# A change to a kernel

A Trainium2 kernel in raw Bass. Each change is traced through the code before it is run; then its result is given, and at the end why.

## The inputs

The reference program's inputs, by name, type and shape:

~~~text
x: float32 [2, 1024, 256]
ctx_1024: float32 [2, 77, 256]
L0_xattn_w_q: float32 [256, 256]
L0_xattn_w_k: float32 [256, 256]
L0_xattn_w_v: float32 [256, 256]
L0_xattn_w_o: float32 [256, 256]
L0_ffn_gate_w: float32 [8, 256]
L0_ffn_w1: float32 [8, 256, 256]
L0_ffn_w2: float32 [8, 256, 256]
L0_ffn_w3: float32 [8, 256, 256]
L0_ffn_sw1: float32 [256, 256]
L0_ffn_sw2: float32 [256, 256]
L0_ffn_sw3: float32 [256, 256]
L0_ffn_expert_bias: float32 [8]
~~~

## The kernel

This version passes the check below. Parts that the changes do not touch are left out, as marked.

~~~python
import numpy as np
import concourse.bass as bass
from concourse import mybir
F32 = mybir.dt.float32
F32R = mybir.dt.float32r
BF16 = mybir.dt.bfloat16
I32 = mybir.dt.int32
U32 = mybir.dt.uint32
ALU = mybir.AluOpType
ACT = mybir.ActivationFunctionType
AXX = mybir.AxisListType.X
P = 128
BATCH, SEQ, DIM = 2, 1024, 256
KEYS, HEADS = 77, 16
HD = DIM // HEADS
TOKENS = BATCH * SEQ
TILES = TOKENS // P
TILES_PER_BATCH = SEQ // P
KT = DIM // P
EXPERTS, TOPK = 8, 2
EPS = 1e-5
BANK = 512
HEADS_PER_BANK = 4
BANK_COLS = HEADS_PER_BANK * KEYS
HALF_COLS = HEADS * KEYS // 2
CHUNKS = -(-HEADS * KEYS // P)
WHOLE_CHUNKS, CHUNK_REST = divmod(HEADS * KEYS, P)
PCOLS = CHUNKS * P
VHEADS = 3
VN = CHUNKS * VHEADS
VW = VHEADS * HD
HV = HD + 1
VALUE_SPLIT = 8
SPLIT_FROM, SPLIT_PARTS = 2, (3, 3, 3, 3, 3, 2, 2, 2, 2, 2, 2)
SCATTERS = {7: (0,), 8: (1,), 9: (2,), 10: (3,), 11: (4,), 12: (5,), 13: (6,), 14: (7,), 15: (8,)}
SHARED_SPLIT = {9: (0,), 10: (1,), 13: (2,), 14: (3,)}
SPLIT_BESIDE = {2: 6, 3: 7, 13: 8, 17: 9, 21: 10, 25: 11, 44: 12, 45: 13, 46: 14, 47: 15}
HOME = (2, 3, 0, 1, 4, 5, 2, 3, 4, 5, 2, 3, 1, 0, 4, 5)
UP = 2 * DIM
EW = KT * UP + KT * DIM
REGION = TOKENS + P
EXPERT, SCORE, ID_EVEN, ID_ODD = DIM, DIM + 2, DIM + 4, DIM + 5
ROW = DIM + 6
ROW_BUFS = 8
LIST_BUFS = 4
RESULTS = TOPK * TOKENS
TILES_B = TOPK * TOKENS // P + EXPERTS - 1
PART = 512
PARTS = (EXPERTS + 1) * EW // PART
PART_ORDER = tuple(range(EXPERTS * EW // PART, PARTS)) + tuple(range(EXPERTS * EW // PART))
SHARED_PARTS = EW // PART
STAGES = 4
PIECE = 256
GROUPS = tuple((t, 2) for t in range(0, TILES, 2))
EARLY = 8
ITEMS = TILES + TILES_B
LAST_EXPERT = EARLY + TILES_B - 1
SUM_GROUPS = tuple((t, 2) for t in range(0, TILES, 2))
SUMS_BESIDE = {
# ... lines 60 to 63 left out
LOWER_AT = {g: 2 * n + k for n, sums in SUMS_BESIDE.items() for k, (lower, g) in enumerate(sums) if lower}
HIGHER_ORDER = tuple(g for sums in SUMS_BESIDE.values() for lower, g in sums if not lower)
OUTS = len(SUM_GROUPS) + 1
LOGIT_COL, COUNT_COL = DIM, DIM + 32
RANK_COL, PEAK_COL = DIM, DIM
TABLE_LINKS, ROW_LINK = 18, 16
SPREAD_WITH = 4
PADS_WITH = 3 * STAGES
FAR, NO_EXPERT = float(EXPERTS * REGION + P), 100.0
ROUNDING = float(P << 23)
ROUNDING_2 = float(2 * P << 23)
WARM_UP = 7
TURNED_BANK = (0, 2, 3)
def head_base(c):
    return min(P * c // KEYS, HEADS - VHEADS)
def group_ending(t):
    for g, (first, n) in enumerate(GROUPS):
        if first + n - 1 == t:
            return g
    return None
CHOICE, MASKS, PLACES = 4, 5, 5
def group_of(t):
    return max(g for g, (first, _) in enumerate(GROUPS) if first <= t)
def shared_tile(n):
    if n < EARLY:
        return n
    return n - TILES_B if n > LAST_EXPERT else None
def item_of(t):
    return t if t < EARLY else t + TILES_B
def split_beside(n):
    return SPLIT_BESIDE.get(n)
def need(eng, semaphore, value):
    if value > 0:
        eng.wait_ge(semaphore, value)
def live(t):
    return 0 <= t < TILES
def parts_at(i):
    if not 0 <= i - SPLIT_FROM < len(SPLIT_PARTS):
        return []
    done = sum(SPLIT_PARTS[:i - SPLIT_FROM])
    return list(range(done, done + SPLIT_PARTS[i - SPLIT_FROM]))
def cols(n, width=DIM):
    return bass.ds(n * width, width)
def v3(t, a):
    return t.rearrange("p (a b) -> p a b", a=a)
def tiles_of(tokens):
    return [tokens[b * SEQ:(b + 1) * SEQ, :].rearrange("(p t) d -> p t d", p=P) for b in range(BATCH)]
def rows_of(tokens, t, n):
    u = t % TILES_PER_BATCH
    return tiles_of(tokens)[t // TILES_PER_BATCH][:, u:u + n, :]
def layer_kernel(nc, x, xt, ctxt, wqt, wkt, wvt, wot, gatet, bias, wffn, out):
    def sb(name, n, dt=F32):
        return nc.alloc_sbuf_tensor(name, [P, n], dt)
    lists = nc.dram_tensor("lists", [EXPERTS * REGION + P, ROW], F32, kind="Internal").ap()
    results = nc.dram_tensor("results", [RESULTS + 2 * P, DIM], F32, kind="Internal").ap()
    resid = sb("resid", TILES * DIM)
    value_rows = nc.dram_tensor("value_rows", [BATCH, HEADS * KEYS, HD], F32, kind="Internal").ap()
    x_t = x2_t = sb("x_t", TILES * DIM)
    rows = sb("rows", ROW_BUFS * ROW)
    wk, wv = rows[:, 0:KT * DIM], rows[:, KT * DIM:2 * KT * DIM]
    early = 2 * KT * DIM
    ctx_t = rows[:, early:early + KT * BATCH * KEYS]
    early += KT * BATCH * KEYS
    k_raw_hi = rows[:, early:early + 2 * BATCH * KEYS].bitcast(F32R)
# ... lines 128 to 152 left out
    pad_rows = sb("pad_rows", ROW)
    ids = sb("ids", TILES)
# ... lines 155 to 164 left out
    probs, probs_t = sb("probs", PCOLS), sb("probs_t", PCOLS)
# ... lines 166 to 168 left out
    chosen, ranks2, dest_f = (sb(n, 4 * TOPK) for n in ("chosen", "ranks2", "dest_f"))
    mask = sb("mask", TILES * EXPERTS, BF16)
    mask_sum = sb("mask_sum", (len(GROUPS) + 1) * EXPERTS, BF16)
    dest = sb("dest", TILES * TOPK, I32)
    rounded, padded, end_row = (sb(n, EXPERTS) for n in ("rounded", "padded", "end_row"))
    passed, passed_n = sb("passed", EXPERTS), sb("passed_n", EXPERTS)
    expert_p, before_p, row_f, row_0 = (sb(n, 1) for n in ("expert_p", "before_p", "row_f", "row_0"))
    spare, limit, blocked, region_e = (sb(n, EXPERTS) for n in ("spare", "limit", "blocked", "region_e"))
    limit_p, twice_p = sb("limit_p", 1), sb("twice_p", 1)
    lower_f, lower_i = sb("lower_f", 2), sb("lower_i", 2, I32)
    column_i, row_i = sb("column_i", 1, I32), sb("row_i", 1, I32)
    tile_d, dump = sb("tile_d", 2 * TILES_B, BF16), sb("dump", TILES_B + 1)
    x2_hi, x2_lo = sb("x2_hi", 2 * DIM, F32R), sb("x2_lo", 2 * DIM, F32R)
    homes = [[v[:, a:a + DIM] for v in pair] for pair, a in (
        ((x2_hi, x2_lo), 0), ((x2_hi, x2_lo), DIM), ((k_hi, k_lo), 0), ((k_hi, k_lo), DIM),
        ((k_hi, k_lo), 2 * BANK_COLS), ((k_hi, k_lo), 2 * BANK_COLS + DIM))]
    shared_hi, shared_lo = ([homes[home][half] for home in HOME] for half in range(2))
    act_s, hid = sb("act_s", DIM), sb("hid", 2 * DIM)
    h_hi, h_lo = sb("h_hi", DIM, F32R), sb("h_lo", DIM, F32R)
    v_raw = hid[0:KEYS, 0:BATCH * DIM]
    v_rows = v_rows0[:, :], act_s[:, 0:CHUNKS * HD]
    is_mine, shares = sb("is_mine", TOPK), sb("shares", TOPK)
    share, place = sb("share", TILES_B), sb("place", TILES_B, I32)
    list_rows = probs[:, 0:LIST_BUFS * ROW]
    y_rows = probs_t[:, 0:2 * DIM]
    expert_f, twice, no_place = (probs_t[:, 2 * DIM + n * TILES_B:2 * DIM + (n + 1) * TILES_B] for n in range(3))
    lower_tiles, higher_tiles = (v3(w_hi[:, cols(n, TILES * DIM)].bitcast(F32), TILES) for n in range(TOPK))
    psum = nc.alloc_psum_tensor("psum", [P, 8 * BANK], F32)
    bank = [psum[:, n * BANK:(n + 1) * BANK] for n in range(8)]
    o_b, q_b, a_b, r_b = bank[4:8]
    hidden_b, ht_b, y_b = (bank[1], bank[0]), bank[3], bank[2]
    score_view = (psum[:, 0:4 * BANK].rearrange("p (g c) -> p g c", g=4)[:, :, 0:BANK_COLS]
                  .rearrange("p g (h k) -> p g h k", k=KEYS))
    s = {name: nc.alloc_semaphore(name) for name in (
        "x0_in x1_in x2_in x3_in xt0_in xt1_in xt2_in xt3_in ctx_in wk_in wq_in wv_in wo_in gate_in bias_in "
        "w_in0 w_in1 w_in2 w_in3 split_hi split_lo "
        "filled masked pads_done k_ps k_high k_low k_masked head_rows v_ps v_out v_stored v_in0 v_in1 v_done "
        "mean_ps centred "
        "ln1_step rstd1_done q_ps q_high q_low s_ps maxed peak_ps peak_out shifted exped pt_ps pt_out "
        "pv_ps inv_done normed at_ps at_out o_ps x1_done ln2_step rstd2_done xn2_done "
        "t2_ps t2_out gate_ps tanh_g route_step rank_ps rank_read place_step dest_done "
        "scat0 scat1 scat2 scat3 scat4 scat5 scat6 scat7 counts_ps dumps table_step expert_ps pad_out "
        "x2_high x2_low b_in0 b_in1 b_in2 b_in3 b_t_ps b_x_high b_x_low b_h_ps b_silu b_hid b_ht_ps b_h_high b_h_low b_y_ps "
        "b_added b_y b_mine b_share b_meta b_out0 b_out1 lower_step lower_in0 lower_in1 lower_sum "
        "c_in0 c_in1 c_in2 c_in3 c_in4 c_in5 c_in6 c_in7 c_sum c_out").split()}
    w_in, scat = [s[f"w_in{n}"] for n in range(STAGES)], [s[f"scat{n}"] for n in range(ROW_BUFS)]
    b_in, b_out = [s[f"b_in{n}"] for n in range(LIST_BUFS)], [s["b_out0"], s["b_out1"]]
    c_in, lower_in = [s[f"c_in{n}"] for n in range(len(SUM_GROUPS))], [s["lower_in0"], s["lower_in1"]]
    links_of = [2 + 2 * n + 7 for _, n in GROUPS]
    links_before = [sum(links_of[:g]) for g in range(len(GROUPS))]
    with nc.Block() as block:
        @block.sync
        def _(sp):
            x_tiles = tiles_of(x)
            resid_tiles = v3(resid[:, :], TILES)
            xt_tiles, turned = xt.rearrange("p (t d) -> p t d", d=DIM), v3(x_t[:, :], TILES)
# ... lines 225 to 236 left out
                             value_rows[b, WHOLE_CHUNKS * P:, :]).then_inc(s[f"v_in{b}"], 16)
            sp.dma_start(turned[:, 3:9, :], xt_tiles[:, 3:9, :]).then_inc(s["xt2_in"], 16)
            sp.dma_start(wo[:, :], wot).then_inc(s["wo_in"], 16)
            sp.dma_start(resid_tiles[:, 3:TILES_PER_BATCH, :], x_tiles[0][:, 3:, :]).then_inc(s["x2_in"], 16)
            for n, part in enumerate(PART_ORDER):
                if n == STAGES:
                    sp.dma_start(turned[:, 9:, :], xt_tiles[:, 9:, :]).then_inc(s["xt3_in"], 16)
                    sp.dma_start(resid_tiles[:, TILES_PER_BATCH:, :], x_tiles[1]).then_inc(s["x3_in"], 16)
                if n == PADS_WITH:
                    sp.wait_ge(s["pads_done"], 4)
                    first_rows = lists[0:EXPERTS * REGION, :].rearrange("(e r) c -> r e c", e=EXPERTS)[0:P]
                    sp.dma_start(first_rows, pad_rows[:, :].unsqueeze(1)
                                 .to_broadcast([P, EXPERTS, ROW])).then_inc(s["pad_out"], 16)
                    sp.dma_start(lists[EXPERTS * REGION:, :], pad_rows[:, :]).then_inc(s["pad_out"], 16)
                need(sp, s["split_lo"], (n - STAGES + 1) * (PART // PIECE))
                sp.dma_start(w_stage[:, cols(n % STAGES, PART)],
                             wffn[:, cols(part, PART)]).then_inc(w_in[n % STAGES], 16)
            sp.wait_ge(s["table_step"], ROW_LINK)
            for n in range(ROW_BUFS):
                sp.wait_ge(scat[n], 16 * TOPK * (TILES // ROW_BUFS))
            for j in range(TILES_B):
                row = sp.value_load(row_i[j:j + 1, 0:1], min_val=0, max_val=EXPERTS * REGION)
                need(sp, s["b_t_ps"], j - LIST_BUFS + 1)
                need(sp, s["b_meta"], j - LIST_BUFS + 1)
                sp.dma_start(list_rows[:, cols(j % LIST_BUFS, ROW)],
                             lists[bass.ds(row, P), :]).then_inc(b_in[j % LIST_BUFS], 16)
            sp.wait_ge(s["lower_step"], 3)
            scattered_before = [sp.value_load(lower_i[0:1, par:par + 1], min_val=8 * (TOKENS // P),
                                              max_val=16 * ((TILES_B + 1) // 2)) for par in range(2)]
            sp.wait_ge(b_out[0], scattered_before[0])
            sp.wait_ge(b_out[1], scattered_before[1])
            for b in range(BATCH):
                t = b * TILES_PER_BATCH
                sp.dma_start(lower_tiles[:, t:t + TILES_PER_BATCH, :],
                             rows_of(results[0:TOKENS, :], t, TILES_PER_BATCH)).then_inc(lower_in[b], 16)
            for par in range(2):
                sp.wait_ge(b_out[par], 16 * ((TILES_B + 1 - par) // 2))
            for n, (t, tiles) in enumerate(SUM_GROUPS):
                sp.dma_start(higher_tiles[:, t:t + tiles, :],
                             rows_of(results[TOKENS:RESULTS, :], t, tiles)).then_inc(c_in[n], 16)
            last = len(SUM_GROUPS) - 1
            for n, g in enumerate(HIGHER_ORDER):
                t, tiles = SUM_GROUPS[g]
                if g == last:
                    tiles = 1
                    sp.wait_ge(s["b_added"], t + 1)
                else:
                    sp.wait_ge(s["c_sum"], n + 1)
                sp.dma_start(rows_of(out, t, tiles), resid_tiles[:, t:t + tiles, :]).then_inc(s["c_out"], 16)
            sp.wait_ge(s["b_added"], TILES)
            sp.dma_start(rows_of(out, TILES - 1, 1), resid_tiles[:, TILES - 1:, :]).then_inc(s["c_out"], 16)
            sp.wait_ge(s["c_out"], 16 * OUTS)
        @block.gpsimd
        def _(pool):
            fills = ((ident, 0.0), (head_of, 1.0), (mean_of, 1.0 / DIM), (val_mask, 1.0), (upper, 1.0), (ones, 1.0),
                     (silu_table, 0.0), (ones_e, 1.0), (minus_half, -0.5), (row_max, 0.0), (v_rows0, 0.0), (act_s, 0.0))
            for t, value in fills:
                pool.memset(t[:, :], value).then_inc(s["filled"], 1)
            pool.memset(probs[:, HEADS * KEYS:PCOLS], 0.0).then_inc(s["filled"], 1)
            for t, pitch, n, per_partition in ((iota_e, 1, EXPERTS, 0), (first_row, 0, 1, P)):
                pool.iota(t[:, :], pattern=[[pitch, n]], base=0, channel_multiplier=per_partition,
# ... lines 298 to 301 left out
            pool.iota(region_e[:, :], pattern=[[REGION, EXPERTS]], base=0, channel_multiplier=0,
                      allow_small_or_imprecise_dtypes=True).then_inc(s["filled"], 1)
            pool.wait_ge(s["filled"], 17)
            def cut(t, op, fill, base, pattern, per_partition):
                pool.affine_select(out=t, in_=t, compare_op=op, fill=fill, base=base, pattern=[pattern],
                                   channel_multiplier=per_partition).then_inc(s["masked"], 1)
            cut(ident[:, :], ALU.not_equal, 1.0, 0, [-1, P], 1)
            cut(head_of[:, :], ALU.is_ge, 0.0, 0, [-HD, 2 * HEADS_PER_BANK], 1)
            pool.wait_ge(s["masked"], 2)
            cut(head_of[:, :], ALU.is_ge, 0.0, HD - 1, [HD, 2 * HEADS_PER_BANK], -1)
            pool.wait_ge(s["masked"], 3)
            pool.tensor_tensor(head_mask[:, :], head_of[:, 0:HEADS_PER_BANK], head_of[:, HEADS_PER_BANK:],
                               ALU.add).then_inc(s["masked"], 1)
            for c in range(CHUNKS):
                cut(val_mask[:, cols(c, VHEADS)], ALU.is_ge, 0.0, P * c - KEYS * head_base(c),
                    [-KEYS, VHEADS], 1)
            pool.wait_ge(s["masked"], 4 + CHUNKS)
            for c in range(CHUNKS):
                cut(val_mask[:, cols(c, VHEADS)], ALU.is_ge, 0.0, KEYS * head_base(c) + KEYS - 1 - P * c,
                    [KEYS, VHEADS], -1)
            cut(upper[:, :], ALU.is_ge, 0.0, -1, [1, P], -1)
            for a, b, value in ((0, ROW, 0.0), (EXPERT, EXPERT + TOPK, -1.0)):
                need(pool, s["pads_done"], 1 if a else 0)
                pool.memset(pad_rows[:, a:b], value).then_inc(s["pads_done"], 1)
            pool.iota(dump[:, :], pattern=[[0, (TILES_B + 1) // 2], [P, 2]], base=RESULTS, channel_multiplier=1,
                      allow_small_or_imprecise_dtypes=True).then_inc(s["dumps"], 1)
            for a, extra in ((ID_EVEN, 0), (ID_ODD, P)):
                pool.iota(pad_rows[:, a:a + 1], pattern=[[0, 1]], base=RESULTS + extra, channel_multiplier=1,
                          allow_small_or_imprecise_dtypes=True).then_inc(s["pads_done"], 1)
            def query_scale(t):
                pool.wait_ge(s["ln1_step"], 3 * (t + 1))
                pool.tensor_tensor(rstd1[:, t:t + 1], ve1[:, t:t + 1], minus_half[:, :],
                                   ALU.pow).then_inc(s["rstd1_done"], 1)
            def norm_scale(t):
                pool.wait_ge(s["ln2_step"], 4 * (t + 1))
                pool.tensor_tensor(rstd2[:, t:t + 1], ve2[:, t:t + 1], minus_half[:, :],
                                   ALU.pow).then_inc(s["rstd2_done"], 1)
                pool.wait_ge(s["rstd2_done"], 2 * t + 1)
                pool.tensor_tensor(shift2[:, t:t + 1], minus_mean[:, t:t + 1], rstd2[:, t:t + 1],
                                   ALU.mult).then_inc(s["rstd2_done"], 1)
            def scatter(t):
                slot = t % ROW_BUFS
                pool.wait_ge(s["dest_done"], group_of(t) + 1)
                if t == 0:
                    pool.wait_ge(s["pad_out"], 32)
                for k in range(TOPK):
                    n = t * TOPK + k
                    pool.indirect_dma_start(
                        lists, bass.IndirectOffsetOnAxis(ap=dest[:, n:n + 1], axis=0),
                        rows[:, cols(slot, ROW)], None).then_inc(scat[slot], 16)
            def low_part(n):
                pool.wait_ge(s["split_hi"], n + 1)
                for piece in range(PART // PIECE):
                    to = bass.ds(PART_ORDER[n] * PART + piece * PIECE, PIECE)
                    of = bass.ds((n % STAGES) * PART + piece * PIECE, PIECE)
                    pool.tensor_tensor(w_lo[:, to], w_stage[:, of], w_hi[:, to].bitcast(F32),
                                       ALU.subtract).then_inc(s["split_lo"], 1)
# ... lines 359 to 370 left out
                    low_part(n)
            scatter(9)
            scatter(10)
            norm_scale(TILES - 2)
            scatter(11)
            norm_scale(TILES - 1)
            for t in range(12, TILES):
                scatter(t)
            for j in range(TILES_B):
                par = j % 2
                pool.wait_ge(s["b_y"], j + 1)
                pool.indirect_dma_start(
                    results, bass.IndirectOffsetOnAxis(ap=place[:, j:j + 1], axis=0),
                    y_rows[:, cols(par)], None).then_inc(b_out[par], 16)
        @block.scalar
        def _(act):
            act.dma_start(ctx_t, ctxt).then_inc(s["ctx_in"], 16)
            act.dma_start(wq[:, :], wqt).then_inc(s["wq_in"], 16)
            act.dma_start(wv, wvt).then_inc(s["wv_in"], 16)
            act.dma_start(gate[:, :], gatet).then_inc(s["gate_in"], 16)
            act.dma_start(bias_b[:, :], bias.partition_broadcast(P)).then_inc(s["bias_in"], 16)
            def copied(to, source, ready, value, done):
                act.wait_ge(s[ready], value)
                act.activation(to, source, ACT.Copy).then_inc(s[done], 1)
            act.wait_ge(s["k_ps"], 1)
            act.activation(k_raw_hi, r_b[:, 0:2 * BATCH * KEYS], ACT.Copy,
                           scale=float(HD) ** -0.5).then_inc(s["k_high"], 1)
            def peaks(i):
                copied(peak_t[:, :], q_b[:, PEAK_COL:PEAK_COL + P], "peak_ps", i + 1, "peak_out")
            def exponentials(i, g):
                if g == 0:
                    act.wait_ge(s["shifted"], i + 1)
                    act.wait_ge(s["rstd1_done"], i + 1)
                act.activation(v3(probs[:, cols(g, HALF_COLS)], 2),
                               v3(psum[:, 2 * g * BANK:2 * (g + 1) * BANK], 2)[:, :, 0:BANK_COLS],
                               ACT.Exp, scale=rstd1[:, i:i + 1]).then_inc(s["exped"], 1)
            def probs_out(i, g):
                n = min(BANK, PCOLS - BANK * g)
                copied(probs_t[:, BANK * g:BANK * g + n], bank[TURNED_BANK[g]][:, 0:n], "pt_ps", 3 * i + g + 1, "pt_out")
            def high_parts(parts):
                for n in parts:
                    act.wait_ge(w_in[n % STAGES], 16 * (n // STAGES + 1))
                    act.activation(w_hi[:, cols(PART_ORDER[n], PART)], w_stage[:, cols(n % STAGES, PART)],
                                   ACT.Copy).then_inc(s["split_hi"], 1)
            def tokens_t(t):
                copied(x2_t[:, cols(t)], r_b[:, 0:DIM], "t2_ps", t + 1, "t2_out")
            def logits(t):
                g = group_ending(t)
                if g is not None:
                    act.wait_ge(s["gate_ps"], t + 1)
                    n = GROUPS[g][1] * EXPERTS
                    act.activation(th[:, 0:n], r_b[:, LOGIT_COL:LOGIT_COL + n], ACT.Tanh,
                                   scale=0.5).then_inc(s["tanh_g"], 1)
            def normed_rows(t):
                slot = t % ROW_BUFS
                act.wait_ge(s["rstd2_done"], 2 * t + 2)
                need(act, scat[slot], 16 * TOPK * (t // ROW_BUFS))
                act.activation(rows[:, slot * ROW:slot * ROW + DIM], resid[:, cols(t)], ACT.Identity,
                               scale=rstd2[:, t:t + 1], bias=shift2[:, t:t + 1]).then_inc(s["xn2_done"], 1)
            def shared_high(t):
                act.wait_ge(s["t2_out"], t + 1)
                before = [u for u in range(t) if HOME[u] == HOME[t]]
                if HOME[t] < 2 and t >= EARLY:
                    act.wait_ge(s["b_h_ps"], LAST_EXPERT + 1 - (HOME[t] + TILES_B - 1) % 2)
                elif before:
                    act.wait_ge(s["b_h_ps"], item_of(before[-1]) + 1)
                elif HOME[t] >= 2:
                    act.wait_ge(s["s_ps"], TILES_PER_BATCH * (HOME[t] // 2))
                act.activation(shared_hi[t], x2_t[:, cols(t)], ACT.Copy).then_inc(s["x2_high"], 1)
            def x_high(j):
                act.wait_ge(s["b_t_ps"], j + 1)
                act.activation(x2_hi[:, cols(j % 2)], q_b[:, 0:DIM], ACT.Copy).then_inc(s["b_x_high"], 1)
            def silu(n):
                act.wait_ge(s["b_h_ps"], n + 1)
# ... lines 445 to 448 left out
                else:
                    j = n - EARLY
                    act.wait_ge(s["b_meta"], j + 1)
                    act.activation(act_s[:, :], gates, ACT.Silu, scale=share[:, j:j + 1]).then_inc(s["b_silu"], 1)
            def step_b(n):
                copied(h_hi[:, :], ht_b[:, 0:DIM], "b_ht_ps", n + 1, "b_h_high")
                if n + 3 < ITEMS and shared_tile(n + 3) is None:
                    x_high(n + 3 - EARLY)
                if n + 2 < ITEMS:
                    silu(n + 2)
                beside = split_beside(n)
                if beside is not None:
                    shared_high(beside)
                if shared_tile(n) is None:
                    j = n - EARLY
                    act.wait_ge(s["b_y_ps"], n + 1)
                    need(act, b_out[j % 2], (j - j % 2) * 8)
                    act.activation(y_rows[:, cols(j % 2)], y_b[:, 0:DIM], ACT.Copy,
                                   scale=share[:, j:j + 1]).then_inc(s["b_y"], 1)
            copied(q_hi[:, :], q_b[:, 0:DIM], "q_ps", 1, "q_high")
            copied(v_raw, o_b[0:KEYS, 0:BATCH * DIM], "v_ps", 1, "v_out")
            act.wait_ge(s["v_out"], 1)
            act.dma_start(value_rows.rearrange("b (h k) d -> k b h d", k=KEYS),
                          v_raw.rearrange("k (b h d) -> k b h d", b=BATCH, d=HD)).then_inc(s["v_stored"], 16)
            for i in range(TILES):
                if live(i - 3):
                    normed_rows(i - 3)
# ... lines 476 to 515 left out
        def _(dve):
# ... lines 517 to 533 left out
            def stats_first(t):
                first_of = {0: "x0_in", 1: "x1_in", 3: "x2_in", TILES_PER_BATCH: "x3_in"}
                if t in first_of:
                    dve.wait_ge(s[first_of[t]], 16)
                dve.bn_stats(stats1[:, :], resid[:, cols(t)]).then_inc(s["ln1_step"], 1)
            def stats_mean(t):
                dve.wait_ge(s["ln1_step"], 3 * t + 1)
                dve.bn_aggr(mv1[:, 2 * t:2 * t + 2], stats1[:, :]).then_inc(s["ln1_step"], 1)
            def stats_variance(t):
                dve.wait_ge(s["ln1_step"], 3 * t + 2)
                ts(ve1[:, t:t + 1], mv1[:, 2 * t + 1:2 * t + 2], EPS, None, ALU.add).then_inc(s["ln1_step"], 1)
            def residual(t):
                x1 = resid[:, cols(t)]
                dve.wait_ge(s["o_ps"], t + 1)
                tt(x1, x1, a_b[:, 0:DIM], ALU.add).then_inc(s["x1_done"], 1)
                dve.wait_ge(s["x1_done"], t + 1)
                dve.bn_stats(stats2[:, :], x1).then_inc(s["ln2_step"], 1)
            def residual_mean(t):
                dve.wait_ge(s["ln2_step"], 4 * t + 1)
                dve.bn_aggr(mv2[:, 2 * t:2 * t + 2], stats2[:, :]).then_inc(s["ln2_step"], 1)
            def residual_variance(t):
                dve.wait_ge(s["ln2_step"], 4 * t + 2)
                ts(ve2[:, t:t + 1], mv2[:, 2 * t + 1:2 * t + 2], EPS, None, ALU.add).then_inc(s["ln2_step"], 1)
                ts(minus_mean[:, t:t + 1], mv2[:, 2 * t:2 * t + 1], -1.0, None, ALU.mult).then_inc(s["ln2_step"], 1)
            def divided(t):
                heads = v3(o_b[:, 0:HEADS * HV], HEADS)
                dve.wait_ge(s["pv_ps"], t + 1)
                dve.reciprocal(row_inv[:, :].unsqueeze(2), heads[:, :, HD:HV]).then_inc(s["inv_done"], 1)
                dve.wait_ge(s["inv_done"], t + 1)
                tt(v3(attn[:, :], HEADS), heads[:, :, 0:HD],
                   row_inv[:, :].unsqueeze(2).to_broadcast([P, HEADS, HD]), ALU.mult).then_inc(s["normed"], 1)
            def query_low(t):
                dve.wait_ge(s["q_high"], t + 1)
                tt(q_lo[:, :], q_b[:, 0:DIM], q_hi[:, :].bitcast(F32), ALU.subtract).then_inc(s["q_low"], 1)
# ... lines 568 to 584 left out
            def route_masks(g):
# ... lines 586 to 590 left out
                dve.wait_ge(step, done)
                dve.wait_ge(s["xn2_done"], first + n)
                best = v3(top8_i[:, 0:w], n)
                for k, op in enumerate((ALU.min, ALU.max)):
# ... lines 595 to 601 left out
                tt(picked[:, 0:2 * w].rearrange("p (t k e) -> p t k e", t=n, k=TOPK), hot,
                   v3(score[:, 0:w], n).unsqueeze(2).to_broadcast([P, n, TOPK, EXPERTS]),
                   ALU.mult).then_inc(step, 1)
                tt(v3(mask[:, first * EXPERTS:first * EXPERTS + w], n), hot[:, :, 0, :], hot[:, :, 1, :],
                   ALU.add).then_inc(step, 1)
                dve.wait_ge(step, done + 5)
                dve.tensor_reduce(meta[:, :, SCORE:SCORE + TOPK],
                                  picked[:, 0:2 * w].rearrange("p (t k e) -> p t k e", t=n, k=TOPK),
                                  axis=AXX, op=ALU.add).then_inc(step, 1)
                with nc.allow_low_precision(reason="counts of at most sixteen are exact in bf16"):
                    dve.tensor_reduce(mask_sum[:, cols(g + 1, EXPERTS)],
                                      mask[:, 0:first * EXPERTS + w].rearrange("p (t e) -> p e t", e=EXPERTS),
                                      axis=AXX, op=ALU.add).then_inc(step, 1)
            def ranks_picked(g):
                first, n = GROUPS[g]
# ... lines 617 to 620 left out
                tt(to, hot, v3(q_b[:, RANK_COL:RANK_COL + w], n).unsqueeze(2)
                   .to_broadcast([P, n, TOPK, EXPERTS]), ALU.mult).then_inc(s["rank_read"], 1)
            def placed_ranks(g):
                first, n = GROUPS[g]
                slot, w = first % ROW_BUFS, n * EXPERTS
                meta = rows[:, slot * ROW:(slot + n) * ROW].rearrange("p (t c) -> p t c", t=n)
                to = picked_r[:, 0:2 * w].rearrange("p (t k e) -> p t k e", t=n, k=TOPK)
                dve.tensor_copy(meta[:, :, EXPERT:EXPERT + TOPK], v3(chosen[:, 0:n * TOPK], n)).then_inc(s["place_step"], 1)
                dve.wait_ge(s["rank_read"], g + 1)
                dve.tensor_reduce(v3(ranks2[:, 0:n * TOPK], n), to, axis=AXX, op=ALU.add).then_inc(s["place_step"], 1)
            def placed_ids(g):
                first, n = GROUPS[g]
                slot = first % ROW_BUFS
                meta = rows[:, slot * ROW:(slot + n) * ROW].rearrange("p (t c) -> p t c", t=n)
                dve.tensor_copy(meta[:, :, ID_EVEN:ID_ODD + 1],
                                ids[:, first:first + n].unsqueeze(2).to_broadcast([P, n, 2])).then_inc(s["place_step"], 1)
            def placed_rows(g):
                n = GROUPS[g][1]
                dve.wait_ge(s["place_step"], 4 * g + 3)
                stt(dest_f[:, 0:n * TOPK], chosen[:, 0:n * TOPK], float(REGION), ranks2[:, 0:n * TOPK],
                    ALU.mult, ALU.add).then_inc(s["place_step"], 1)
            def placed_last(g):
                first, n = GROUPS[g]
                dve.wait_ge(s["place_step"], 4 * g + 4)
                dve.tensor_copy(dest[:, first * TOPK:(first + n) * TOPK],
                                dest_f[:, 0:n * TOPK]).then_inc(s["dest_done"], 1)
            def placed(g):
                placed_ranks(g)
                placed_ids(g)
                placed_rows(g)
                placed_last(g)
            def shared_low(t):
                dve.wait_ge(s["x2_high"], t + 1)
                tt(shared_lo[t], x2_t[:, cols(t)], shared_hi[t].bitcast(F32),
                   ALU.subtract).then_inc(s["x2_low"], 1)
            dve.wait_ge(s["masked"], 1)
            dve.tensor_reduce(head_row[:, :], ident[:, :].rearrange("p (g j) -> p j g", g=4)[:, 0:HEADS_PER_BANK, :],
                              axis=AXX, op=ALU.add).then_inc(s["head_rows"], 1)
            dve.wait_ge(s["head_rows"], 1)
            ts(v3(of_head[:, :], HEADS_PER_BANK), head_row[:, :].unsqueeze(2)
               .to_broadcast([P, HEADS_PER_BANK, KEYS]), -1.0, None, ALU.mult).then_inc(s["head_rows"], 1)
            dve.wait_ge(s["k_high"], 1)
            stt(k_raw_lo, r_b[:, 0:2 * BATCH * KEYS], float(HD) ** -0.5, k_raw_hi.bitcast(F32),
                ALU.mult, ALU.subtract).then_inc(s["k_low"], 1)
            dve.wait_ge(s["mean_ps"], 1)
            tt(v3(wq_c[:, :], KT), v3(wq[:, :], KT), a_b[:, 0:DIM].unsqueeze(1).to_broadcast([P, KT, DIM]),
# ... lines 667 to 712 left out
            def x_low(j):
                par = j % 2
                dve.wait_ge(s["b_x_high"], j + 1)
                tt(x2_lo[:, cols(par)], q_b[:, 0:DIM], x2_hi[:, cols(par)].bitcast(F32),
                   ALU.subtract).then_inc(s["b_x_low"], 1)
            def hidden(n):
# ... lines 719 to 722 left out
                if shared_tile(n) is not None:
                    tt(to, act_s[:, :], up, ALU.mult).then_inc(s["b_hid"], 1)
                else:
                    j = n - EARLY
                    stt(to, up, share[:, j:j + 1], act_s[:, :], ALU.mult, ALU.mult).then_inc(s["b_hid"], 1)
            def h_low(n):
                dve.wait_ge(s["b_h_high"], n + 1)
                tt(h_lo[:, :], ht_b[:, 0:DIM], h_hi[:, :].bitcast(F32), ALU.subtract).then_inc(s["b_h_low"], 1)
            def lower_summed(g):
                t, tiles = SUM_GROUPS[g]
                acc = v3(resid[:, :], TILES)[:, t:t + tiles, :]
                dve.wait_ge(lower_in[t // TILES_PER_BATCH], 16)
                dve.wait_ge(s["b_added"], sum(2 * item_of(u) < LOWER_AT[g] for u in range(t + tiles)))
                tt(acc, acc, lower_tiles[:, t:t + tiles, :], ALU.add).then_inc(s["lower_sum"], 1)
            def higher_summed(g):
                t, tiles = SUM_GROUPS[g]
                acc = v3(resid[:, :], TILES)[:, t:t + tiles, :]
                dve.wait_ge(c_in[g], 16)
                dve.wait_ge(s["lower_sum"], g + 1)
                if g < len(SUM_GROUPS) - 1:
                    dve.wait_ge(s["b_added"], t + tiles)
                tt(acc, acc, higher_tiles[:, t:t + tiles, :], ALU.add).then_inc(s["c_sum"], 1)
            def shared_added(n):
                t = shared_tile(n)
                dve.wait_ge(s["b_y_ps"], n + 1)
                g = t // 2
                if LOWER_AT[g] <= 2 * n:
                    dve.wait_ge(s["lower_sum"], g + 1)
                if g == len(SUM_GROUPS) - 1:
                    dve.wait_ge(s["c_sum"], HIGHER_ORDER.index(g) + 1)
                acc = resid[:, cols(t)]
                tt(acc, acc, y_b[:, 0:DIM], ALU.add).then_inc(s["b_added"], 1)
            def mine(j):
                buf = j % LIST_BUFS
                if j == 0:
                    dve.wait_ge(s["expert_ps"], 4)
                dve.wait_ge(b_in[buf], 16 * (j // LIST_BUFS + 1))
                a = buf * ROW
                ts(is_mine[:, :], list_rows[:, a + EXPERT:a + EXPERT + TOPK], expert_f[:, j:j + 1], float(TOKENS),
                   ALU.is_equal, ALU.mult).then_inc(s["b_mine"], 1)
            def my_share(j):
                a = (j % LIST_BUFS) * ROW
                dve.wait_ge(s["b_mine"], j + 1)
                stt(shares[:, :], is_mine[:, :], 1.0 / TOKENS, list_rows[:, a + SCORE:a + SCORE + TOPK],
                    ALU.mult, ALU.mult).then_inc(s["b_share"], 1)
                a += (ID_EVEN, ID_ODD)[j % 2]
                stt(place[:, j:j + 1], list_rows[:, a:a + 1], no_place[:, j:j + 1], is_mine[:, 1:2],
                    ALU.max, ALU.add).then_inc(s["b_share"], 1)
                dve.wait_ge(s["b_share"], 2 * (j + 1))
                tt(share[:, j:j + 1], shares[:, 0:1], shares[:, 1:2], ALU.add).then_inc(s["b_meta"], 1)
            def step_b(n):
                h_low(n)
                m = n + 3
                expert = m < ITEMS and shared_tile(m) is None
                if expert:
                    mine(m - EARLY)
                if expert:
                    x_low(m - EARLY)
                    my_share(m - EARLY)
                added = SUMS_BESIDE.get(n, ())
                if added:
                    summed(*added[0])
                if n + 2 < ITEMS:
                    hidden(n + 2)
                beside = split_beside(n)
                if beside is not None:
                    shared_low(beside)
                if shared_tile(n) is not None:
                    shared_added(n)
                if added:
                    summed(*added[1])
            def summed(lower, g):
                if lower:
                    lower_summed(g)
                else:
                    higher_summed(g)
# ... lines 799 to 829 left out
            placed_last(last)
            ts(spare[:, :], n_rows, float(-P), 0.0, ALU.add, ALU.max).then_inc(table, 1)
            h_low(1)
            hidden(2)
# ... lines 834 to 837 left out
            dve.tensor_tensor_scan(end_row[:, :], ones_e[:, :], padded[:, :], 0.0,
                                   ALU.mult, ALU.add).then_inc(table, 1)
            dve.wait_ge(table, 3)
            tt(limit[:, :], spare[:, :], region_e[:, :], ALU.add).then_inc(table, 1)
            shared_low(5)
            dve.wait_ge(table, 4)
            ts(passed[:, :], end_row[:, :], first_row[:, :], None, ALU.is_le).then_inc(table, 1)
            dve.wait_ge(table, 6)
            dve.tensor_reduce(expert_p[:, :], passed[:, :], axis=AXX, op=ALU.add).then_inc(table, 1)
            tt(passed_n[:, :], passed[:, :], padded[:, :], ALU.mult).then_inc(table, 1)
            stt(blocked[:, :], passed[:, :], FAR, limit[:, :], ALU.mult, ALU.add).then_inc(table, 1)
            dve.wait_ge(table, 8)
            dve.tensor_reduce(before_p[:, :], passed_n[:, :], axis=AXX, op=ALU.add).then_inc(table, 1)
            stt(row_f[:, :], expert_p[:, :], float(REGION), first_row[:, :], ALU.mult, ALU.add).then_inc(table, 1)
            dve.wait_ge(table, 9)
            dve.tensor_reduce(limit_p[:, :], blocked[:, :], axis=AXX, op=ALU.min).then_inc(table, 1)
            ts(column_i[:, :], expert_p[:, :], float(EXPERTS - 1), float(EW), ALU.min, ALU.mult).then_inc(table, 1)
            dve.wait_ge(table, 11)
            ts(row_0[:, :], row_f[:, :], before_p[:, :], float(EXPERTS * REGION),
               ALU.subtract, ALU.min).then_inc(table, 1)
            ts(tile_d[:, 0:TILES_B], ident[:, 0:TILES_B], expert_p[:, :], None, ALU.mult).then_inc(table, 1)
            dve.wait_ge(table, 14)
            ts(row_i[:, :], row_0[:, :], limit_p[:, :], None, ALU.min).then_inc(table, 1)
            ts(twice_p[:, :], row_0[:, :], limit_p[:, :], 0.0, ALU.subtract, ALU.max).then_inc(table, 1)
            dve.wait_ge(table, 17)
            ts(tile_d[:, TILES_B:], ident[:, 0:TILES_B], twice_p[:, :], None, ALU.mult).then_inc(table, 1)
            hidden(4)
            shared_low(split_beside(2))
# ... lines 866 to 868 left out
            dve.wait_ge(s["expert_ps"], 1)
            ts(twice[:, :], r_b[:, COUNT_COL + TILES_B:COUNT_COL + 2 * TILES_B], float(P), first_row[:, :],
               ALU.mult, ALU.is_gt).then_inc(s["expert_ps"], 1)
            dve.wait_ge(s["expert_ps"], 2)
            stt(expert_f[:, :], twice[:, :], NO_EXPERT, r_b[:, COUNT_COL:COUNT_COL + TILES_B],
                ALU.mult, ALU.add).then_inc(s["expert_ps"], 1)
            dve.wait_ge(s["dumps"], 1)
            tt(no_place[:, :], twice[:, :], dump[:, 0:TILES_B], ALU.mult).then_inc(s["expert_ps"], 1)
            ends = end_row[:, EXPERTS - 2:EXPERTS - 1]
            ts(lower_f[:, 0:1], ends, P / 2, ROUNDING_2, ALU.add, ALU.add).then_inc(s["lower_step"], 1)
            ts(lower_f[:, 1:2], ends, -P / 2, ROUNDING_2, ALU.add, ALU.add).then_inc(s["lower_step"], 1)
            dve.wait_ge(s["lower_step"], 2)
            ts(lower_i[:, :], lower_f[:, :], -ROUNDING_2, 16.0 / (2 * P), ALU.add, ALU.mult).then_inc(s["lower_step"], 1)
            for n in range(SPREAD_WITH + 1, ITEMS):
                step_b(n)
        @block.tensor
        def _(pe):
            mm = pe.matmul
            def product(to, stationary, moving, start=True, stop=True, group=True):
                (ah, al), (bh, bl) = stationary, moving
                mm(to, ah, bl, start=start, stop=False, skip_group_check=not group)
                mm(to, al, bh, start=False, stop=False, skip_group_check=not group)
                return mm(to, ah, bh, start=False, stop=stop and group, skip_group_check=not group)
            def transposed(to, source):
                for kt in range(KT):
                    last = pe.transpose(to[:, cols(kt, P)], source[:, cols(kt, P)], ident[:, :])
                return last
# ... lines 896 to 926 left out
            def peaks(t):
                pe.wait_ge(s["maxed"], t + 1)
                pe.transpose(q_b[:, PEAK_COL:PEAK_COL + P], row_max[:, :], ident[:, :]).then_inc(s["peak_ps"], 1)
# ... lines 930 to 938 left out
            def probs_transposed(t, lo, hi):
                for c in range(lo, hi):
                    last = pe.transpose(bank[TURNED_BANK[c // 4]][:, cols(c % 4, P)], probs[:, cols(c, P)], ident[:, :])
                    if c % 4 == 3 or c == CHUNKS - 1:
                        last.then_inc(s["pt_ps"], 1)
# ... lines 944 to 955 left out
            def attn_transposed(t):
                pe.wait_ge(s["normed"], t + 1)
                need(pe, s["x1_done"], t)
                transposed(a_b, attn).then_inc(s["at_ps"], 1)
# ... lines 960 to 967 left out
            def normed_transposed(t):
                pe.wait_ge(s["xn2_done"], t + 1)
                g = group_of(t)
                if GROUPS[g][0] == t:
                    need(pe, s["tanh_g"], g)
                slot = t % ROW_BUFS
                transposed(r_b, rows[:, slot * ROW:slot * ROW + DIM]).then_inc(s["t2_ps"], 1)
# ... lines 975 to 1000 left out
            def counted():
                mm(r_b[:, COUNT_COL:COUNT_COL + EXPERTS], ones[:, :],
                   mask_sum[:, cols(len(GROUPS), EXPERTS)]).then_inc(s["counts_ps"], 1)
            def experts_spread():
                pe.wait_ge(s["table_step"], TABLE_LINKS)
                mm(r_b[:, COUNT_COL:COUNT_COL + 2 * TILES_B], ones[:, :], tile_d[:, :]).then_inc(s["expert_ps"], 1)
# ... lines 1007 to 1053 left out
            def rows_transposed(j):
                need(pe, s["b_x_low"], j)
                pe.wait_ge(b_in[j % LIST_BUFS], 16 * (j // LIST_BUFS + 1))
                transposed(q_b, list_rows[:, cols(j % LIST_BUFS, ROW)]).then_inc(s["b_t_ps"], 1)
            def first_column(n):
                if shared_tile(n) is not None:
                    return EXPERTS * EW
                j = n - EARLY
                return pe.value_load(column_i[j:j + 1, 0:1], min_val=0, max_val=(EXPERTS - 1) * EW)
# ... lines 1063 to 1077 left out
            def hidden_transposed(n):
                pe.wait_ge(s["b_hid"], n + 1)
                transposed(ht_b, hid[:, cols(n % 2)]).then_inc(s["b_ht_ps"], 1)
# ... lines 1081 to 1087 left out
            def step_b(n):
                hidden_transposed(n)
                if n + 3 < ITEMS and shared_tile(n + 3) is None:
                    if n + 3 == EARLY:
                        pe.wait_ge(s["split_lo"], PARTS * (PART // PIECE))
                    rows_transposed(n + 3 - EARLY)
                if n + 2 < ITEMS:
                    gate_up(n + 2, ahead[0])
                column = first_column(n)
                if n + 3 < ITEMS:
                    ahead[0] = first_column(n + 3)
                down(n, column)
# ... lines 1100 to 1133 left out
_OUT = ((BATCH, SEQ, DIM), "float32")
def _partition_first(w_t):
    n = w_t.shape[-1]
    return np.ascontiguousarray(w_t.reshape(KT, P, n).transpose(1, 0, 2).reshape(P, KT * n))
def kernel(**inputs):
# ... lines 1139 to 1143 left out
    order = np.arange(DIM).reshape(2, 2, DIM // 4).transpose(1, 0, 2).reshape(DIM)
    def expert(w1, w3, w2):
        up = _partition_first(np.concatenate([w1.T, w3.T], axis=1))
        return np.concatenate([up, _partition_first(w2.T)], axis=1)
# ... lines 1148 to 1163 left out
    args = [nc.dram_tensor(n, v.shape, mybir.dt.from_np(v.dtype), kind="ExternalInput").ap()
            for n, v in arrays.items()]
    out = nc.dram_tensor("out_x", (TOKENS, DIM), mybir.dt.from_np(np.dtype(_OUT[1])), kind="ExternalOutput").ap()
# ... lines 1167 to 1170 left out
~~~

## The check

Each version is built for the chip and then run in the instruction-level simulator with its race detector on. The run must end, and the outputs must be finite and agree with the reference within bounds. A version can fail by a data race, a semaphore race, a deadlock, NaN or inf, wrong values, a read of memory that it has not written, or a refusal by the build. The simulator fills memory that was never written with NaN and refuses most reads of bytes that still belong to an earlier tile.

## Change 1, to the kernel above

~~~diff
--- before.py
+++ after.py
@@ -39,10 +39,10 @@
 UP = 2 * DIM
 EW = KT * UP + KT * DIM
 REGION = TOKENS + P
-EXPERT, SCORE, ID_EVEN, ID_ODD = DIM, DIM + 2, DIM + 4, DIM + 5
-ROW = DIM + 6
+EXPERT, SCORE, ID = DIM, DIM + 2, DIM + 4
 ROW_BUFS = 8
-LIST_BUFS = 4
+LIST_BUFS = RESULT_BUFS = 4
+ROW = ID + RESULT_BUFS
 RESULTS = TOPK * TOKENS
 TILES_B = TOPK * TOKENS // P + EXPERTS - 1
 PART = 512
@@ -71,7 +71,7 @@
 PADS_WITH = 3 * STAGES
 FAR, NO_EXPERT = float(EXPERTS * REGION + P), 100.0
 ROUNDING = float(P << 23)
-ROUNDING_2 = float(2 * P << 23)
+ROUNDING_Y = float(RESULT_BUFS * P << 23)
 WARM_UP = 7
 TURNED_BANK = (0, 2, 3)
 def head_base(c):
@@ -115,7 +115,7 @@
     def sb(name, n, dt=F32):
         return nc.alloc_sbuf_tensor(name, [P, n], dt)
     lists = nc.dram_tensor("lists", [EXPERTS * REGION + P, ROW], F32, kind="Internal").ap()
-    results = nc.dram_tensor("results", [RESULTS + 2 * P, DIM], F32, kind="Internal").ap()
+    results = nc.dram_tensor("results", [RESULTS + RESULT_BUFS * P, DIM], F32, kind="Internal").ap()
     resid = sb("resid", TILES * DIM)
     value_rows = nc.dram_tensor("value_rows", [BATCH, HEADS * KEYS, HD], F32, kind="Internal").ap()
     x_t = x2_t = sb("x_t", TILES * DIM)
@@ -175,7 +175,7 @@
     expert_p, before_p, row_f, row_0 = (sb(n, 1) for n in ("expert_p", "before_p", "row_f", "row_0"))
     spare, limit, blocked, region_e = (sb(n, EXPERTS) for n in ("spare", "limit", "blocked", "region_e"))
     limit_p, twice_p = sb("limit_p", 1), sb("twice_p", 1)
-    lower_f, lower_i = sb("lower_f", 2), sb("lower_i", 2, I32)
+    lower_f, lower_i = sb("lower_f", RESULT_BUFS), sb("lower_i", RESULT_BUFS, I32)
     column_i, row_i = sb("column_i", 1, I32), sb("row_i", 1, I32)
     tile_d, dump = sb("tile_d", 2 * TILES_B, BF16), sb("dump", TILES_B + 1)
     x2_hi, x2_lo = sb("x2_hi", 2 * DIM, F32R), sb("x2_lo", 2 * DIM, F32R)
@@ -190,8 +190,8 @@
     is_mine, shares = sb("is_mine", TOPK), sb("shares", TOPK)
     share, place = sb("share", TILES_B), sb("place", TILES_B, I32)
     list_rows = probs[:, 0:LIST_BUFS * ROW]
-    y_rows = probs_t[:, 0:2 * DIM]
-    expert_f, twice, no_place = (probs_t[:, 2 * DIM + n * TILES_B:2 * DIM + (n + 1) * TILES_B] for n in range(3))
+    y_rows, of_tiles = probs_t[:, 0:RESULT_BUFS * DIM], probs_t[:, RESULT_BUFS * DIM:]
+    expert_f, twice, no_place = (of_tiles[:, cols(n, TILES_B)] for n in range(3))
     lower_tiles, higher_tiles = (v3(w_hi[:, cols(n, TILES * DIM)].bitcast(F32), TILES) for n in range(TOPK))
     psum = nc.alloc_psum_tensor("psum", [P, 8 * BANK], F32)
     bank = [psum[:, n * BANK:(n + 1) * BANK] for n in range(8)]
@@ -209,10 +209,10 @@
         "t2_ps t2_out gate_ps tanh_g route_step rank_ps rank_read place_step dest_done "
         "scat0 scat1 scat2 scat3 scat4 scat5 scat6 scat7 counts_ps dumps table_step expert_ps pad_out "
         "x2_high x2_low b_in0 b_in1 b_in2 b_in3 b_t_ps b_x_high b_x_low b_h_ps b_silu b_hid b_ht_ps b_h_high b_h_low b_y_ps "
-        "b_added b_y b_mine b_share b_meta b_out0 b_out1 lower_step lower_in0 lower_in1 lower_sum "
+        "b_added b_y b_mine b_share b_meta b_out0 b_out1 b_out2 b_out3 lower_step lower_in0 lower_in1 lower_sum "
         "c_in0 c_in1 c_in2 c_in3 c_in4 c_in5 c_in6 c_in7 c_sum c_out").split()}
     w_in, scat = [s[f"w_in{n}"] for n in range(STAGES)], [s[f"scat{n}"] for n in range(ROW_BUFS)]
-    b_in, b_out = [s[f"b_in{n}"] for n in range(LIST_BUFS)], [s["b_out0"], s["b_out1"]]
+    b_in, b_out = [s[f"b_in{n}"] for n in range(LIST_BUFS)], [s[f"b_out{n}"] for n in range(RESULT_BUFS)]
     c_in, lower_in = [s[f"c_in{n}"] for n in range(len(SUM_GROUPS))], [s["lower_in0"], s["lower_in1"]]
     links_of = [2 + 2 * n + 7 for _, n in GROUPS]
     links_before = [sum(links_of[:g]) for g in range(len(GROUPS))]
@@ -243,7 +243,7 @@
                     sp.dma_start(turned[:, 9:, :], xt_tiles[:, 9:, :]).then_inc(s["xt3_in"], 16)
                     sp.dma_start(resid_tiles[:, TILES_PER_BATCH:, :], x_tiles[1]).then_inc(s["x3_in"], 16)
                 if n == PADS_WITH:
-                    sp.wait_ge(s["pads_done"], 4)
+                    sp.wait_ge(s["pads_done"], 2 + RESULT_BUFS)
                     first_rows = lists[0:EXPERTS * REGION, :].rearrange("(e r) c -> r e c", e=EXPERTS)[0:P]
                     sp.dma_start(first_rows, pad_rows[:, :].unsqueeze(1)
                                  .to_broadcast([P, EXPERTS, ROW])).then_inc(s["pad_out"], 16)
@@ -260,17 +260,19 @@
                 need(sp, s["b_meta"], j - LIST_BUFS + 1)
                 sp.dma_start(list_rows[:, cols(j % LIST_BUFS, ROW)],
                              lists[bass.ds(row, P), :]).then_inc(b_in[j % LIST_BUFS], 16)
-            sp.wait_ge(s["lower_step"], 3)
-            scattered_before = [sp.value_load(lower_i[0:1, par:par + 1], min_val=8 * (TOKENS // P),
-                                              max_val=16 * ((TILES_B + 1) // 2)) for par in range(2)]
+            sp.wait_ge(s["lower_step"], RESULT_BUFS + 1)
+            scattered_before = [sp.value_load(lower_i[0:1, n:n + 1], min_val=16 * (TOKENS // P // RESULT_BUFS),
+                                              max_val=16 * -(-TILES_B // RESULT_BUFS)) for n in range(RESULT_BUFS)]
             sp.wait_ge(b_out[0], scattered_before[0])
             sp.wait_ge(b_out[1], scattered_before[1])
+            sp.wait_ge(b_out[2], scattered_before[2])
+            sp.wait_ge(b_out[3], scattered_before[3])
             for b in range(BATCH):
                 t = b * TILES_PER_BATCH
                 sp.dma_start(lower_tiles[:, t:t + TILES_PER_BATCH, :],
                              rows_of(results[0:TOKENS, :], t, TILES_PER_BATCH)).then_inc(lower_in[b], 16)
-            for par in range(2):
-                sp.wait_ge(b_out[par], 16 * ((TILES_B + 1 - par) // 2))
+            for n in range(RESULT_BUFS):
+                sp.wait_ge(b_out[n], 16 * len(range(n, TILES_B, RESULT_BUFS)))
             for n, (t, tiles) in enumerate(SUM_GROUPS):
                 sp.dma_start(higher_tiles[:, t:t + tiles, :],
                              rows_of(results[TOKENS:RESULTS, :], t, tiles)).then_inc(c_in[n], 16)
@@ -323,10 +325,10 @@
             for a, b, value in ((0, ROW, 0.0), (EXPERT, EXPERT + TOPK, -1.0)):
                 need(pool, s["pads_done"], 1 if a else 0)
                 pool.memset(pad_rows[:, a:b], value).then_inc(s["pads_done"], 1)
-            pool.iota(dump[:, :], pattern=[[0, (TILES_B + 1) // 2], [P, 2]], base=RESULTS, channel_multiplier=1,
+            pool.iota(dump[:, :], pattern=[[0, -(-TILES_B // RESULT_BUFS)], [P, RESULT_BUFS]], base=RESULTS, channel_multiplier=1,
                       allow_small_or_imprecise_dtypes=True).then_inc(s["dumps"], 1)
-            for a, extra in ((ID_EVEN, 0), (ID_ODD, P)):
-                pool.iota(pad_rows[:, a:a + 1], pattern=[[0, 1]], base=RESULTS + extra, channel_multiplier=1,
+            for n in range(RESULT_BUFS):
+                pool.iota(pad_rows[:, ID + n:ID + n + 1], pattern=[[0, 1]], base=RESULTS + n * P, channel_multiplier=1,
                           allow_small_or_imprecise_dtypes=True).then_inc(s["pads_done"], 1)
             def query_scale(t):
                 pool.wait_ge(s["ln1_step"], 3 * (t + 1))
@@ -377,11 +379,11 @@
             for t in range(12, TILES):
                 scatter(t)
             for j in range(TILES_B):
-                par = j % 2
+                buf = j % RESULT_BUFS
                 pool.wait_ge(s["b_y"], j + 1)
                 pool.indirect_dma_start(
                     results, bass.IndirectOffsetOnAxis(ap=place[:, j:j + 1], axis=0),
-                    y_rows[:, cols(par)], None).then_inc(b_out[par], 16)
+                    y_rows[:, cols(buf)], None).then_inc(b_out[buf], 16)
         @block.scalar
         def _(act):
             act.dma_start(ctx_t, ctxt).then_inc(s["ctx_in"], 16)
@@ -462,8 +464,8 @@
                 if shared_tile(n) is None:
                     j = n - EARLY
                     act.wait_ge(s["b_y_ps"], n + 1)
-                    need(act, b_out[j % 2], (j - j % 2) * 8)
-                    act.activation(y_rows[:, cols(j % 2)], y_b[:, 0:DIM], ACT.Copy,
+                    need(act, b_out[j % RESULT_BUFS], 16 * (j // RESULT_BUFS))
+                    act.activation(y_rows[:, cols(j % RESULT_BUFS)], y_b[:, 0:DIM], ACT.Copy,
                                    scale=share[:, j:j + 1]).then_inc(s["b_y"], 1)
             copied(q_hi[:, :], q_b[:, 0:DIM], "q_ps", 1, "q_high")
             copied(v_raw, o_b[0:KEYS, 0:BATCH * DIM], "v_ps", 1, "v_out")
@@ -632,8 +634,8 @@
                 first, n = GROUPS[g]
                 slot = first % ROW_BUFS
                 meta = rows[:, slot * ROW:(slot + n) * ROW].rearrange("p (t c) -> p t c", t=n)
-                dve.tensor_copy(meta[:, :, ID_EVEN:ID_ODD + 1],
-                                ids[:, first:first + n].unsqueeze(2).to_broadcast([P, n, 2])).then_inc(s["place_step"], 1)
+                dve.tensor_copy(meta[:, :, ID:ROW],
+                                ids[:, first:first + n].unsqueeze(2).to_broadcast([P, n, RESULT_BUFS])).then_inc(s["place_step"], 1)
             def placed_rows(g):
                 n = GROUPS[g][1]
                 dve.wait_ge(s["place_step"], 4 * g + 3)
@@ -765,7 +767,7 @@
                 dve.wait_ge(s["b_mine"], j + 1)
                 stt(shares[:, :], is_mine[:, :], 1.0 / TOKENS, list_rows[:, a + SCORE:a + SCORE + TOPK],
                     ALU.mult, ALU.mult).then_inc(s["b_share"], 1)
-                a += (ID_EVEN, ID_ODD)[j % 2]
+                a += ID + j % RESULT_BUFS
                 stt(place[:, j:j + 1], list_rows[:, a:a + 1], no_place[:, j:j + 1], is_mine[:, 1:2],
                     ALU.max, ALU.add).then_inc(s["b_share"], 1)
                 dve.wait_ge(s["b_share"], 2 * (j + 1))
@@ -875,10 +877,12 @@
             dve.wait_ge(s["dumps"], 1)
             tt(no_place[:, :], twice[:, :], dump[:, 0:TILES_B], ALU.mult).then_inc(s["expert_ps"], 1)
             ends = end_row[:, EXPERTS - 2:EXPERTS - 1]
-            ts(lower_f[:, 0:1], ends, P / 2, ROUNDING_2, ALU.add, ALU.add).then_inc(s["lower_step"], 1)
-            ts(lower_f[:, 1:2], ends, -P / 2, ROUNDING_2, ALU.add, ALU.add).then_inc(s["lower_step"], 1)
-            dve.wait_ge(s["lower_step"], 2)
-            ts(lower_i[:, :], lower_f[:, :], -ROUNDING_2, 16.0 / (2 * P), ALU.add, ALU.mult).then_inc(s["lower_step"], 1)
+            for n in range(RESULT_BUFS):
+                ts(lower_f[:, n:n + 1], ends, float(P * (RESULT_BUFS - 1 - 2 * n) // 2), ROUNDING_Y,
+                   ALU.add, ALU.add).then_inc(s["lower_step"], 1)
+            dve.wait_ge(s["lower_step"], RESULT_BUFS)
+            ts(lower_i[:, :], lower_f[:, :], -ROUNDING_Y, 16.0 / (RESULT_BUFS * P),
+               ALU.add, ALU.mult).then_inc(s["lower_step"], 1)
             for n in range(SPREAD_WITH + 1, ITEMS):
                 step_b(n)
         @block.tensor
~~~

### Trace

1. The hunks in order.
- Constants: `ID_EVEN, ID_ODD` become `ID = DIM + 4`; `RESULT_BUFS = 4`; `ROW` goes from 262 to 264.
- `ROUNDING_2` becomes `ROUNDING_Y`.
- `results` has 512 dump rows where it had 256.
- `lower_f`, `lower_i` have 4 columns where they had 2.
- `y_rows` takes 4 slots of `probs_t`; `expert_f`, `twice`, `no_place` move behind them.
- Semaphores `b_out2`, `b_out3` are added and the `b_out` list has 4 entries.
- SP: `pads_done` wait, `lower_step` wait, four loads from `lower_i`, four waits, final waits on `b_out`.
- Pool: `dump` pattern, `pad_rows` id columns, scatter slot.
- ACT: slot and wait of the `y_rows` write.
- DVE: four id copies per row, id column of `place`, `lower_f`/`lower_i` arithmetic.

2. Sizes. HEADS·KEYS = 1232, CHUNKS = 10, PCOLS = 1280. TILES_B = 4096/128 + 7 = 39. `y_rows` is `probs_t` columns 0..1023; `of_tiles` is 1024..1279, 256 columns, and three views of 39 use 117. `list_rows` needs 4·264 = 1056 of 1280. The tensors grow by 64 bytes (`rows`), 8 (`pad_rows`) and 16 (`lower_f`, `lower_i`) per partition, which is small, and the total cannot be formed from the printed lines. The semaphore names count to 121, against the 256 on the core, of which some are reserved.

3. Does a row of `rows` get all 264 columns written before `scatter`? Columns 0..255 come from `normed_rows`, 256..257 from `placed_ranks`, 258..259 from `route_masks`' reduce into `SCORE`, and 260..263 from `meta[:, :, ID:ROW]` with `[P, n, RESULT_BUFS]`, where ROW−ID = 4. The increments in `place_step` stay at four per group, so `4 * g + 3` and `4 * g + 4` still hold. `scatter` waits for `dest_done`, which follows them. Slots now start at 264·slot, shifting by at most 14 columns against the early aliases (`wk`, `wv`, `ctx_t`, `k_raw_hi`). Those feed the key and value setup; normalised row 0 is written only at i = 3, after its attention. Some alias lines are left out; the printed ones show no late reader.

4. Pads. The first memset covers 0..263 and increments to 1; the second waits for 1 and covers 256..257. Four iotas write columns 260..263 after that wait, giving 2 + 4 = 6, and SP waits for `2 + RESULT_BUFS` = 6. The iotas overlap the first memset only, which the wait for 1 already covers, and each column is written by one iota. Pad ids are 4096 + 128n + p.

5. `dump` has 40 columns. The pattern `[[0, 10], [P, 4]]` yields 40 elements, the last dimension fastest, so column j holds 4096 + 128·(j%4) + p. The highest is 4096 + 384 + 127 = 4607, inside 4608 rows. `place` is max(id, no_place) + is_mine[1]; on a pad row the expert is −1 and on a repeated row `expert_f` is at least 100, so the addend is 0 there. A tile holding both pads and dumped rows would use row offset p for each, so indices stay distinct within one scatter. The id column `ID + j % RESULT_BUFS` matches the dump column's buffer.

6. Can two scatters in flight write one dump row? Tiles j and j+4 share rows. ACT for j=4 runs `need(act, b_out[0], 16)`, so scatter 0 has landed before `b_y` reaches 5, and Pool's scatter 4 waits for that. Middle trip j=22: buffer 2, wait 16·5 = 80, which is tiles 2, 6, 10, 14, 18. Last j=38: buffer 2, wait 144, tiles 2..34, nine of them. Real (token, choice) rows occur once. Tiles j..j+3 go to different 128-row dump blocks. The Trainium skill's DMA page asks for one semaphore per in-flight slot and for the full 16; each `b_out` has only one scatter outstanding. The same wait covers reuse of the `y_rows` slot.

7. Who last used the new `y_rows` columns 512..1023 and the moved 1024..1140? `probs_out` on ACT writes them and the PE reads them for PV. DVE's `twice` write follows `expert_ps`, which follows the routing of the last tile; that follows `x1_done`, `o_ps`, `normed` and `pv_ps` for t=15, so the PE reads are over. The first ACT write into slot 2 follows `b_y_ps` for an expert item, later on the same PE. The three tables and the four slots are disjoint, so a result cannot overwrite `expert_f` while `mine` reads it. The body of `values` is left out; `divided` waits for `pv_ps`.

8. `lower_f` arithmetic. `RESULT_BUFS * P << 23` parses as 512·2^23 = 2^32, where the fp32 step is 512. Addends `P * (3 - 2n) // 2` are 192, 64, −64, −192, exact. With T = ends/128 the rounded quantity is (T−n)/4 + 3/8. For remainders 0, 1, 2, 3 the fractions are .375, .625, .875, 1.125, which round to 0, 1, 1, 1: the ceiling of (T−n)/4, with no ties. A sum under 2^32 would have a finer step, but ends is at least 2048, since every token has a lower choice among experts 0..6. Then 512k · 16/512 = 16k, exact in int32.

9. Bounds of the loads: `min_val` is 16·(16//4) = 64. T=16, n=3: ceil(13/4) = 4, so 64, just inside. `max_val` is 160; T ≤ 39 gives at most 10·16 = 160. All four loads are of written columns: four DVE increments, a wait for 4, the fifth instruction, and SP waits for 5.

10. Do the four dynamic waits cover every tile j < T? T=17: counts 5, 4, 4, 4, total 17, tiles 0..16. The old pair gave 9 and 8, the same set. Hence the DMA of `results[0:TOKENS]` into `w_hi` still follows all tiles of experts 0..6, whose weights it overwrites, and the deadlock question for `lower_summed` is unchanged in what must finish first. The final waits are 160, 160, 160, 144, that is 10+10+10+9 = 39 tiles, so every scatter to the upper half has landed before `higher_tiles` is loaded.

11. Could the looser ACT wait break the order of `place`? `place[:, j]` is written before `b_share` reaches 2(j+1), before `b_meta` j+1. ACT's `silu` waits for that `b_meta` before it can raise `b_y` j+1, which Pool awaits. That closes it. Operands: the DVE instructions read and write SBUF; the Pool iotas touch SBUF only. The only PSUM operand in the changed ACT copy is `y_b`, as its source.

12. Weighing. No fault was found. The riskiest new access is the reuse of dump rows and `y_rows` slots with four scatters open, closed by `need(act, b_out[j % RESULT_BUFS], 16 * (j // RESULT_BUFS))`; next is the rounding to counts, which checks for all four remainders. The residual risk lies in left-out lines and in the small space growth. The forecast is a pass.

Verdict before the run: it passes the check (chance of passing: 90 in 100).

### Result

The version passed the check. It also gave the right result on a Trainium2 chip.

## Why change 1 passed

A near version failed with a data race:

~~~text
RaceCondition: Single-core race (core 0)
WRITE(results) without proper synchronization with prior op WRITE(results) that updates b_out0 to 112, but this WRITE only waited on b_out0 >= 96. Both are SDMA packets (numbered per (queue, engine) ring, over the whole run, in the order their producers registered them): prior is packet #56 on SWDGE queue 0 (qPoolDynamic) engine 0; current is packet #58 on SWDGE queue 0 (qPoolDynamic) engine 0: same ring (engine 0), but no packet from #56 up to (not including) #58 carries DMB or WB, and a bit on the later packet itself orders nothing before it. Remedy: DMB or WB on the earlier packet (or one b [cut]
[cut]
~~~

From that version to this one (the hunks that bear on the fault; one other is left out):

~~~diff
--- before.py
+++ after.py
@@ -40,8 +40,8 @@
 EW = KT * UP + KT * DIM
 REGION = TOKENS + P
-EXPERT, SCORE, ID_EVEN, ID_ODD = DIM, DIM + 2, DIM + 4, DIM + 5
-ROW = DIM + 6
+EXPERT, SCORE, ID = DIM, DIM + 2, DIM + 4
 ROW_BUFS = 8
 LIST_BUFS = RESULT_BUFS = 4
+ROW = ID + RESULT_BUFS
 RESULTS = TOPK * TOKENS
 TILES_B = TOPK * TOKENS // P + EXPERTS - 1
@@ -116,5 +116,5 @@
         return nc.alloc_sbuf_tensor(name, [P, n], dt)
     lists = nc.dram_tensor("lists", [EXPERTS * REGION + P, ROW], F32, kind="Internal").ap()
-    results = nc.dram_tensor("results", [RESULTS + 2 * P, DIM], F32, kind="Internal").ap()
+    results = nc.dram_tensor("results", [RESULTS + RESULT_BUFS * P, DIM], F32, kind="Internal").ap()
     resid = sb("resid", TILES * DIM)
     value_rows = nc.dram_tensor("value_rows", [BATCH, HEADS * KEYS, HD], F32, kind="Internal").ap()
@@ -326,8 +326,8 @@
                 need(pool, s["pads_done"], 1 if a else 0)
                 pool.memset(pad_rows[:, a:b], value).then_inc(s["pads_done"], 1)
-            pool.iota(dump[:, :], pattern=[[0, (TILES_B + 1) // 2], [P, 2]], base=RESULTS, channel_multiplier=1,
+            pool.iota(dump[:, :], pattern=[[0, -(-TILES_B // RESULT_BUFS)], [P, RESULT_BUFS]], base=RESULTS, channel_multiplier=1,
                       allow_small_or_imprecise_dtypes=True).then_inc(s["dumps"], 1)
-            for a, extra in ((ID_EVEN, 0), (ID_ODD, P)):
-                pool.iota(pad_rows[:, a:a + 1], pattern=[[0, 1]], base=RESULTS + extra, channel_multiplier=1,
+            for n in range(RESULT_BUFS):
+                pool.iota(pad_rows[:, ID + n:ID + n + 1], pattern=[[0, 1]], base=RESULTS + n * P, channel_multiplier=1,
                           allow_small_or_imprecise_dtypes=True).then_inc(s["pads_done"], 1)
             def query_scale(t):
@@ -635,6 +635,6 @@
                 slot = first % ROW_BUFS
                 meta = rows[:, slot * ROW:(slot + n) * ROW].rearrange("p (t c) -> p t c", t=n)
-                dve.tensor_copy(meta[:, :, ID_EVEN:ID_ODD + 1],
-                                ids[:, first:first + n].unsqueeze(2).to_broadcast([P, n, 2])).then_inc(s["place_step"], 1)
+                dve.tensor_copy(meta[:, :, ID:ROW],
+                                ids[:, first:first + n].unsqueeze(2).to_broadcast([P, n, RESULT_BUFS])).then_inc(s["place_step"], 1)
             def placed_rows(g):
                 n = GROUPS[g][1]
@@ -768,5 +768,5 @@
                 stt(shares[:, :], is_mine[:, :], 1.0 / TOKENS, list_rows[:, a + SCORE:a + SCORE + TOPK],
                     ALU.mult, ALU.mult).then_inc(s["b_share"], 1)
-                a += (ID_EVEN, ID_ODD)[j % 2]
+                a += ID + j % RESULT_BUFS
                 stt(place[:, j:j + 1], list_rows[:, a:a + 1], no_place[:, j:j + 1], is_mine[:, 1:2],
                     ALU.max, ALU.add).then_inc(s["b_share"], 1)
~~~

Four scatters into `results` may now be open at once. `need(act, b_out[j % RESULT_BUFS], 16 * (j // RESULT_BUFS))` makes tile j wait for tile j−4 only, so tiles j and j−2 are unordered. The easiest break is a shared dump row. Here `a += ID + j % RESULT_BUFS`, the four pad iotas and the `dump` pattern `[P, RESULT_BUFS]` give each buffer its own 128 rows. Tiles that share a block are four apart, and the wait orders them.

The near version has `LIST_BUFS = RESULT_BUFS = 4` but keeps `(ID_EVEN, ID_ODD)[j % 2]` and a `dump` of period two, so tiles j and j+2 share rows. Its message fits: `b_out0` reaches 112 with the seventh scatter of buffer 0, tile 24. A writer that knows only `b_out0 >= 96` and shares its parity is likely tile 26. If each scatter is one packet per ring, 32 list scatters plus 24 and 26 give #56 and #58. The message names no rows.

In the original kernel two buffers matched two blocks, and ACT's wait on `b_out[j % 2]` ordered j−2. The deciding rule is in the message and on the Trainium skill's DMA page: the writes of two packets on one ring are not ordered without a barrier or a completion wait. No read covers rows from `RESULTS` up.

The trace in hindsight. The forecast was right. Steps 5 and 6 decided it: dump blocks of period four against a wait on tile j−4, the very pairing the near version lacks. Step 10 is false in "all tiles of experts 0..6, whose weights it overwrites": `lower_tiles` covers columns 0 to 4095 of `w_hi`, and EW is 1536, so it overwrites experts 0 and 1 and part of 2. The ordering it draws still holds. The other numbers recount correctly, among them 121 semaphores, waits of 80 and 144, and final counts of 160, 160, 160, 144. Step 3 on the early aliases, and step 7 on the reads of `probs_t`, rested partly on left-out lines; the pass settles these and the space question for the simulator, and the chip run gave the right result.

To carry over. When the buffers of a scatter increase in number while each waits only for its own buffer's previous scatter, check that every shared destination, dump rows included, repeats with the new period and not the old one.
